# A change to a kernel

A Trainium2 kernel in raw Bass. Each change is traced through the code before it is run; then its result is given, and at the end why.

## The inputs

From the reference program:

~~~python
kernel_name = 'mk_gnn_ffn_d1_gnn_r8_0ffe34'
~~~

The reference program's inputs, by name, type and shape:

~~~text
x: float32 [6250, 256]
src: int32 [100000]
dst: int32 [100000]
L0_gnn_W: float32 [256, 256]
L0_gnn_att_src: float32 [8, 32]
L0_gnn_att_dst: float32 [8, 32]
L0_gnn_bias: float32 [256]
L0_gnn_ln_scale: float32 [256]
L0_gnn_ln_bias: float32 [256]
L0_ffn_W_gat: float32 [256, 16]
L0_ffn_att_src: float32 [4, 4]
L0_ffn_att_dst: float32 [4, 4]
L0_ffn_b_gat: float32 [16]
L0_ffn_ln_gamma: float32 [16]
L0_ffn_ln_beta: float32 [16]
L0_ffn_W1: float32 [4, 256, 512]
L0_ffn_b1: float32 [4, 512]
L0_ffn_W2: float32 [4, 512, 256]
L0_ffn_b2: float32 [4, 256]
L0_ffn_edge_index: int32 [2, 131072]
~~~

## The kernel

This version passes the check below. Parts that the changes do not touch are left out, as marked.

~~~python
import concourse.bass as bass
from concourse import mybir
from contextlib import ExitStack
N = 6250
T = 49
NP = T * 128
D = 256
BLK = 128
CH = 4
NSL = 4
CG = 8
RUN = 7
# ... lines 13 to 31 left out
def build(nc, x_d, src_d, dst_d, W_d, as_d, ad_d, bias_d, lns_d, lnb_d, Wg_d, gas_d, gad_d, bg_d, gam_d, bet_d,
# ... lines 33 to 37 left out
    X = mybir.AxisListType.X
    ctx = ExitStack()
    with ctx:
# ... lines 41 to 46 left out
        def sems(names):
            return [sem(n) for n in names.split()]
        flags = sb("flags", [1, 16], i32)
        g1, g2 = Graph(), Graph()
        g1.n, g1.E, g1.J, g1.H, g1.C = 1, 100000, 782, 8, 32
        g2.n, g2.E, g2.J, g2.H, g2.C = 2, 131072, 1024, 4, 4
        for q in (g1, g2):
# ... lines 54 to 60 left out
            q.P = q.R if q.n == 1 else 32
# ... lines 62 to 66 left out
            q.tab = sb(f"tab{q.n}", [128, (T + 1) * 2 * q.H])
# ... lines 68 to 72 left out
        J1, K1, NC1 = g1.J, g1.K, g1.NCH
# ... lines 74 to 76 left out
        FULL1 = g1.E // (RUN * BLK)
# ... lines 78 to 82 left out
        g1.dl = home[:, 1664:2448]
        g1.idx = idx1f[:, 0:NC1].bitcast(u32)
        g2.idx = sb("idx2", [128, 1136], u32)
        Y_d = nc.dram_tensor("Y", (25, 4, 128, 2 * D), f32).ap()
        big = sb("big", [128, (T + 1) * g1.R])
        x_f = sb("x_sb", [128, T * D])
        x_sb = x_f[:, :].rearrange("p (t d) -> p t d", d=D)
        acc1 = big[:, :].rearrange("p (t r) -> p t r", r=g1.R)
        acc2f = home[:, 2448:2448 + (T + 1) * g2.AR]
        acc2 = acc2f.rearrange("p (t r) -> p t r", r=g2.AR)
        xT = acc1
        early = sb("early", [128, 4608])
# ... lines 95 to 101 stand in the diff
        biasB, lnsB, lnbB = early[:, 3632:3888], early[:, 3888:4144], early[:, 4144:4400]
        Wx2 = sb("Wx2", [128, 2, 24])
        gatB = sb("gatB", [128, 2, 16])
        gB = sb("gB", [128, 3, 16])
        b2B = sb("b2B", [128, 4, D])
        b1c = sb("b1c", [128, 4, 4])
        iota = sb("iota", [128, 128])
        ident = sb("ident", [128, 128])
        ident16 = sb("ident16", [128, 128], b16)
        tri = sb("tri", [128, 128])
        ones = sb("ones", [128, 128])
# ... lines 113 to 124 left out
        rs1 = sb("rs1", [128, T])
        mv2 = sb("mv2", [128, T, 2])
        rs2 = sb("rs2", [128, T])
        nb1 = sb("nb1", [128, T])
        asall = sb("asall", [128, T, 8])
        mv3, rs3, nb3 = mv1, rs1, nb1
        Gb = sb("Gb", [128, NSL, CH, g1.R])
# ... lines 132 to 140 left out
        tab31f = early[:, 0:1200].bitcast(b16)
# ... lines 142 to 148 left out
        ad2 = big[:, T * g1.R:T * g1.R + 128].rearrange("p (c h) -> p c h", h=8)
        sums2 = [asall[:, :, :].rearrange("p t h -> p (t h)")[:, 160 * n:160 * n + 160].rearrange("p (c r) -> p c r", r=20)
# ... lines 151 to 154 left out
        me, mr, mx = (early[:, 768 * n:768 * n + 768].rearrange("p (s d) -> p s d", s=3) for n in range(3))
        mx3 = early[:, 2304:2816].rearrange("p (s d) -> p s d", s=2)
        hrow2 = early[:, 2816:3328].rearrange("p (s t r) -> p s t r", s=2, t=8)
        bias3, lnb3 = early[:, 4400:4528].bitcast(b16), early[:, 3632:3760].bitcast(b16)
        b3rest, b3part, b3row = Gb[:, 0, 0, 0:256], Gb[:, 1, 0, 0:128].bitcast(b16), Gb[:, 2, 0, 0:128].bitcast(b16)
        ones16 = sb("ones16", [128, 128], b16)
        pbank = [pb(f"pb{i}", [128, 512]) for i in range(8)]
# ... lines 162 to 171 left out
        dlT = tmp(8, f16, 448)
        run0, run0i, runT, runR = (big[:, 9216 + 128 * n:9216 + 128 * n + ROWS1] for n in range(4))
        run0i, runT, runR = (z.bitcast(i32) for z in (run0i, runT, runR))
# ... lines 175 to 185 stand in the diff
        bF2 = x_f[:, 1024:1536].bitcast(f16)
        msk = [x_f[:, 1536 + 512 * n:2048 + 512 * n].bitcast(f16) for n in range(3)]
        pos2, inc2, cnt2 = xtmp(3, f32), xtmp(4, f32), xtmp(5, f32)
# ... lines 189 to 243 left out
        pieces += [g1.tmf[:, 0:1024].bitcast(f32), iota16[:, 0:1024].bitcast(f32)]
# ... lines 245 to 259 left out
        tabO = early[:, 2640:2640 + 20 * T].rearrange("p (t r) -> p t r", r=20)
# ... lines 261 to 274 left out
                e.wait_ge(p_dn, len(downs) + pe_tiles.index((n, 1)) + 1)
            else:
                e.wait_ge(v_out, outs(n))
# ... lines 278 to 284 stand in the diff
        l_ta, l_tg = sems("l_ta1 l_ta2"), sems("l_tg1 l_tg2")
        xs = {n: sem("x_" + n) for n in ("v", "p", "z", "m", "go_p", "end_p")}
        l_g = sems("l_g0 l_g1 l_g2 l_g3")
        l_d1, s_dlT, v_oT, p_tp, a_w32, p_ad, v_z, a_ex, v_msg, p_sum, v_add = sems(
            "l_d1 s_dlT v_oT p_tp a_w32 p_ad v_z a_ex v_msg p_sum v_add")
        l_dr = sems("l_dr0 l_dr1")
        s_bF, v_mk, p_mk, s_dg, p_tot2, s_tm2, s_tails, s_base, p_ps, v_pk = sems(
            "s_bF v_mk p_mk s_dg p_tot2 s_tm2 s_tails s_base p_ps v_pk")
        s_lane, v_bv, a_av, p_pl, s_idx2 = sems("s_lane v_bv a_av p_pl s_idx2")
        l_x2 = sems("l_x2_0 l_x2_1 l_x2_2 l_x2_3 l_x2_4")
        s_xz, v_mid, a_mid, p_mid, g_mid, s_g, s_b3 = sems("s_xz v_mid a_mid p_mid g_mid s_g s_b3")
        s_self, a_self, s_start2, p_last = sems("s_self a_self s_start2 p_last")
        names2 = "v_st v_oh a_tw p_ad v_z a_ex v_ms p_sm v_wh v_ad"
        main2 = dict(zip(names2.split(), sems(" ".join(n + "2" for n in names2.split()))))
        main2["l_g"], main2["l_dr"] = sems("l_gg0 l_gg1 l_gg2"), sems("l_dq0 l_dq1")
        s_left, l_left, l_back = sems("s_left l_left l_back")
        xo = {n: sem("o_" + n) for n in ("d", "v", "p", "a", "go_p", "go_a", "end_p", "end_a")}
        p_d2, a_d2, l_d2 = sems("p_d2 a_d2 l_d2")
        l_w1, l_y = sems("l_w10 l_w11"), sems("l_y0 l_y1 l_y2")
        p_up, a_gel, p_dn, v_y = sems("p_up a_gel p_dn v_y")
        s_sc, a_sc, v_out, l_o = sems("s_sc a_sc v_out l_o")
        l_yr = sems("l_yr0 l_yr1 l_yr2 l_yr3 l_yr4 l_yr5")
        l_y2 = l_yr + l_x2[0:4] + l_dr + [l_wa]
# ... lines 308 to 312 left out
        def sort_order():
# ... lines 314 to 319 left out
            for w in range(2):
                yield 1500, [("row", w)]
# ... lines 322 to 344 left out
            due.append(spent)
            spent += cost
        FILL1 = (NG1 - 5) * CG
# ... lines 348 to 354 stand in the diff
        def ffn_order():
            def up(bi):
                for f in range(4):
# ... lines 358 to 392 left out
        def sp_ffn(sp, op):
# ... lines 394 to 402 left out
            if op[0] == "down":
                _, bi, j = op
                n = downs[(bi, j)]
                if n in stores:
# ... lines 407 to 410 left out
                    sp.dma_start(Y_d[ti // 2, ei, :, 0:k * D], Yb[sl][:, 0:k, :].rearrange("p t d -> p (t d)")).then_inc(l_y[sl], 16)
# ... lines 412 to 430 left out
        def sp_runs(sp, buf, ap, done):
            for lo, hi in ((0, 96), (96, FULL1)):
                sp.dma_start(buf[lo:hi, :], ap[lo * 896:hi * 896].rearrange("(p j) -> p j", j=896)).then_inc(done, 16)
            sp.dma_start(buf[FULL1:FULL1 + 1, 0:g1.E - 896 * FULL1], ap[896 * FULL1:g1.E].rearrange("(p j) -> p j", p=1)).then_inc(done, 16)
# ... lines 435 to 443 left out
        def sp_far(sp):
            reg = sp.alloc_register("sp_far")
            sp.load([reg], flags[0:1, 0:1])
            with sp.If_ne(reg, 0):
# ... lines 448 to 450 left out
                sp.dma_start(x_sb, g1.table.rearrange("(t p) r -> p t r", p=128)[:, :, 0:D]).then_inc(l_far, 16)
                sp.wait_ge(s_far, 2)
            sp.free_register(reg)
        def sync_program(sp):
# ... lines 455 to 457 left out
            sp.dma_start(x_sb[:, 0:12, :], xv[:, 0:12, :]).then_inc(l_x2[0], 16)
            sp.dma_start(Wt, W_d.rearrange("(k p) n -> p k n", p=128), **slow).then_inc(l_wa, 16)
            sp.dma_start(Wx1[:, :, 0:D], W_d.rearrange("(k p) n -> p k n", p=128), **slow).then_inc(l_wa, 16)
            for dst, srcap in ((attB[:, 0, :], as_d), (attB[:, 1, :], ad_d)):
                sp.dma_start(dst, srcap.rearrange("h c -> (h c)").partition_broadcast(128), **slow).then_inc(l_wa, 16)
            sp.dma_start(x_sb[:, 12:24, :], xv[:, 12:24, :]).then_inc(l_x2[1], 16)
            sp.wait_ge(s_stage, 2)
            sp_runs(sp, R1S, src_d, l_e1)
            for k in range(2, 4):
                sp.dma_start(x_sb[:, 12 * k:12 * k + 12, :], xv[:, 12 * k:12 * k + 12, :]).then_inc(l_x2[k], 16)
            sp.wait_ge(s_stage, 3)
            sp.dma_start(x_sb[0:N - 48 * 128, 48, :], x_d[48 * 128:N, :]).then_inc(l_x2[4], 16)
            rows_in = [(biasB, bias_d), (lnsB, lns_d), (lnbB, lnb_d), (gB[:, 0, :], bg_d), (gB[:, 1, :], gam_d), (gB[:, 2, :], bet_d)]
            for i in range(T):
                sp.wait_ge(a_hc, i + 1)
                sp.dma_start(g1.table[128 * i:128 * i + 128, :], hrow[i % 4]).then_inc(l_h[i % 4], 16)
# ... lines 474 to 478 left out
                if 11 <= i < 17:
                    sp.dma_start(rows_in[i - 11][0], rows_in[i - 11][1].partition_broadcast(128), **slow).then_inc(l_w, 16)
                if i == 17:
# ... lines 482 to 488 stand in the diff
            sp.wait_ge(s_dlT, 1)
            sp.dma_start(dlT_d.rearrange("(p k) n -> p (k n)", k=RUN), dlT[0:ROWS1, :]).then_inc(l_d1, 16)
            sp.wait_ge(l_d1, 16)
# ... lines 492 to 502 left out
            for k in range(4):
                sp.dma_start(x_sb[:, 12 * k:12 * k + 12, :], xv[:, 12 * k:12 * k + 12, :]).then_inc(l_x2[k], 16)
            sp.wait_ge(s_xz, 1)
            sp.dma_start(x_sb[0:N - 48 * 128, 48, :], x_d[48 * 128:N, :]).then_inc(l_x2[4], 16)
# ... lines 507 to 513 left out
            for g in range(len(GE)):
                n = GE[g] - GL[g] + 1
                sp.wait_ge(a_mid, a_at[("hc", g)])
                sp.dma_start(g2.table[128 * GL[g]:128 * GE[g] + 128, :].rearrange("(t p) r -> p t r", p=128),
                             hrow2[:, g % 2, 0:n, :]).then_inc(l_h[g % 2], 16)
# ... lines 519 to 521 left out
            with sp.If_ne(reg, 0):
                sp.wait_ge(l_h[0], 16 * 17)
                sp.wait_ge(l_h[1], 16 * 15)
# ... lines 525 to 537 left out
            def yload(n):
# ... lines 539 to 541 left out
                if n % NY < NW:
                    sp.dma_start(whole[n % NY].rearrange("p (e c) -> p e c", e=4)[:, :, 0:k * D],
                                 Y_d[n, :, :, 0:k * D].rearrange("e p c -> p e c")).then_inc(l_y2[n % NY], 16)
                else:
                    for ei in range(4):
                        sp.dma_start(pieces[4 * (n % NY - NW) + ei][:, 0:k * D], Y_d[n, ei, :, 0:k * D]).then_inc(l_y2[n % NY], 16)
# ... lines 548 to 551 left out
            for n in range(25):
# ... lines 553 to 556 left out
                if n < 24:
                    sp.dma_start(out_d[n * 256:n * 256 + 256, :].rearrange("(t p) d -> p t d", p=128),
                                 x_sb[:, 2 * n:2 * n + 2, :]).then_inc(l_o, 16)
                else:
                    sp.dma_start(out_d[48 * 128:N, :], x_sb[0:N - 48 * 128, 48, :]).then_inc(l_o, 16)
# ... lines 562 to 564 left out
        def sp_true_peaks(sp, q, flagged, ready):
# ... lines 566 to 568 left out
            with sp.If_ne(reg, 0):
                sp.wait_ge(s_ready, ready)
                sp.dma_start(q.asrc.rearrange("(t p) h -> p t h", p=128), asall[:, :, 0:q.H]).then_inc(l_ta[q.n - 1], 16)
# ... lines 572 to 600 left out
        def pool_program(g):
# ... lines 602 to 605 left out
            g.memset(ones[:, :], 1.0).then_inc(s_c, 1)
# ... lines 607 to 609 left out
            for out, op in ((ident, ALU.is_equal), (tri, ALU.is_gt), (ident16, ALU.is_equal)):
                g.affine_select(out=out[:, :], in_=ones[:, :], compare_op=op, fill=0.0, base=0, pattern=[[1, 128]],
                                channel_multiplier=-1).then_inc(s_c, 1)
            g.affine_select(out=rmask[:, :], in_=ones[:, 0:1], compare_op=ALU.is_gt, fill=0.0, base=N - 48 * 128,
# ... lines 614 to 616 left out
            for out, row in ((bias3, biasB), (lnb3, lnbB)):
                rest = row
                for n in range(3):
                    g.tensor_copy(b3part, rest).then_inc(*gb.one())
                    g.wait_ge(*gb.now())
                    g.tensor_scalar(out if n == 0 else b3row, b3part, ident[:, n:n + 1], None, ALU.mult).then_inc(*gb.one())
                    if n < 2:
                        g.tensor_tensor(b3rest, rest, b3part, ALU.subtract).then_inc(*gb.one())
                    g.wait_ge(*gb.now())
                    if n:
                        g.tensor_tensor(out, out, b3row, ALU.add).then_inc(*gb.one())
# ... lines 628 to 633 stand in the diff
                for k in range(CG):
                    c = i * CG + k
                    if i >= 4 and k % 2 == 0:
                        g.wait_ge(p_sum, (i - 4) * CG + k + 2)
                    g.indirect_dma_start(out=G1[i % 4][:, k, :], out_offset=None, in_=g1.table,
                                         in_offset=bass.IndirectOffsetOnAxis(ap=g1.idx[:, c:c + 1], axis=0)).then_inc(l_g[i % 4], 16)
            gc = Tick(s_g)
            g.wait_ge(s_xz, 2)
            for kind, n in mid_g:
                if kind == "n":
                    uh = acc1[:, n, 0:256].rearrange("p (h c) -> p h c", c=32)
                    g.tensor_tensor(uh, uh, rec1[:, n, :].unsqueeze(2).broadcast_to([128, 8, 32]), ALU.mult).then_inc(g_mid, 1)
                    continue
                mv, rs, last = (mv2, rs2, "ag") if kind == "p2" else (mv3, rs3, "g3")
# ... lines 648 to 652 left out
                g.tensor_scalar(rs[:, o].bitcast(i32), t.bitcast(i32), -0.5, 1597463007.0, ALU.mult, ALU.add).then_inc(*gc.one())
                g.tensor_scalar(h, t, -0.5, None, ALU.mult).then_inc(*gc.one())
                g.wait_ge(*gc.now())
                for step in range(3):
                    g.tensor_tensor(t, rs[:, o], rs[:, o], ALU.mult).then_inc(*gc.one())
# ... lines 658 to 662 left out
                    if step < 2 or kind == "p3":
                        g.tensor_tensor(rs[:, o], rs[:, o], t, ALU.mult).then_inc(*gc.one())
                        g.wait_ge(*gc.now())
                    else:
                        g.tensor_tensor(rs[:, o], rs[:, o], t, ALU.mult).then_inc(g_mid, 1)
                if kind == "p3":
                    g.tensor_scalar(t, mv[:, o, 0], -1.0, None, ALU.mult).then_inc(*gc.one())
                    g.wait_ge(*gc.now())
                    g.tensor_tensor(nb3[:, o], t, rs[:, o], ALU.mult).then_inc(g_mid, 1)
# ... lines 672 to 689 stand in the diff
                a.wait_ge(p_hot, turn_at(k))
                a.copy(CT[k % 2], hot_bank[:, 0:128]).then_inc(a_av, 1)
            if op[0] == "hot":
# ... lines 693 to 697 left out
        def a_ffn(a, op):
            if op[0] == "up" and op[3] == 1:
# ... lines 700 to 705 left out
                a.activation(hh[:, bi % 2, f, 0:nt * 128], pbank[b][:, 0:nt * 128], ACT.Gelu,
                             bias=b1c[:, ei, f:f + 1]).then_inc(a_gel, 1)
        def a_edges2(a, m, lo, hi, base, fill, tag):
            regs = [a.alloc_register(f"acr{tag}_{k}") for k in range(W2)]
            nf = 0
            def tables(i, u):
# ... lines 712 to 715 left out
                for k in range(u * CH, u * CH + CH):
                    t = a.copy(tabw[:, i % 2, 24 * k:24 * k + 24],
# ... lines 718 to 762 left out
        def scalar_program(a):
            a.wait_ge(s_c, 10)
            def deviations(k):
                lo, hi = xgroups[k]
                a.wait_ge(s_mv, k + 1)
                a.activation(rs1[:, lo:hi], mv1[:, lo:hi, 1], ACT.Sqrt, bias=epsc[:, :]).then_inc(a_rs, 1)
# ... lines 769 to 782 stand in the diff
            a.wait_ge(l_h[3], 16 * 12)
            for k in range(11):
                a.activation(big[:, 1200 * k:1200 * k + 1200], ones[:, 0:1].broadcast_to([128, 1200]), ACT.Copy,
                             scale=0.0).then_inc(a_rs, 1)
            reg = a.alloc_register("a_run")
            def first_halves(i):
                for n in runs_of(i):
                    a.load([reg], g1.tm[0:1, 128 * K1 + n:128 * K1 + n + 1])
# ... lines 791 to 793 left out
                    a.activation(tabr[n % RING], tab31f[:, bass.ds(o, 48)], ACT.Copy, scale=maskA[:, n:n + 1]).then_inc(a_tabA, 1)
                    a.activation(tabs[n % RING], tab31f[:, bass.ds(o + 48, 48)], ACT.Copy, scale=maskB[:, n:n + 1]).then_inc(a_tabA, 1)
# ... lines 796 to 798 left out
            for i in range(NG1 + 1):
                e = i - 1
                if i >= 1:
# ... lines 802 to 804 left out
                    a.copy(S1[:, e % 2, :, :].rearrange("p c n -> p (c n)"), pbank[0][:, :].bitcast(b16)).then_inc(a_w32, 1)
# ... lines 806 to 819 left out
            for kind, i in mid_a:
                u, g = acc1[:, i, 0:256], i
                if kind == "a1":
                    a.wait_ge(l_x2[i // 12], 32)
                    if i >= 3:
                        a.wait_ge(p_mid, p_at[("A", i - 3)])
                    a.activation(mx[:, i % 3, :], x_sb[:, i, :], ACT.Identity, scale=rs1[:, i:i + 1], bias=nb1[:, i:i + 1]).then_inc(a_mid, 1)
# ... lines 827 to 832 left out
                if kind == "f1":
# ... lines 834 to 839 left out
                    a.activation(mx3[:, i % 2, :], x_sb[:, i, :], ACT.Identity, scale=rs3[:, i:i + 1], bias=nb3[:, i:i + 1]).then_inc(a_mid, 1)
                if kind == "xt":
                    a.wait_ge(p_mid, p_at[("tr", i)])
                    a.copy(xT[:, i, 0:256], pbank[i % 2][:, 0:256]).then_inc(a_mid, 1)
                if kind == "hc":
                    a.wait_ge(p_mid, p_at[("ft", GE[g])])
                    if g >= 2:
                        a.wait_ge(l_h[g % 2], 16 * (13 - g % 2 + g // 2))
                    a.copy(hrow2[:, g % 2, 0:GE[g] - GL[g] + 1, 0:20], mid_F(g)[:, :, 0:20]).then_inc(a_mid, 1)
# ... lines 849 to 853 left out
            a.wait_ge(l_h[0], 16 * 17)
            a.wait_ge(l_h[1], 16 * 15)
# ... lines 856 to 865 left out
            a.activation(late_ct, late_ct, ACT.Sqrt, scale=1.0 / 16, bias=epsc[:, :]).then_inc(a_sc, 1)
# ... lines 867 to 869 left out
            for kind, q in out_a:
# ... lines 871 to 877 left out
                else:
                    a.wait_ge(p_dn, len(downs) + q + 1)
                    a.copy(x_sb[:, 2 * n + j, :], pbank[q % 2][:, 0:D]).then_inc(a_sc, 1)
# ... lines 881 to 895 left out
        def mid_order():
# ... lines 897 to 899 left out
            for k in range(200):
                row = [[], [], []]
# ... lines 902 to 953 left out
            return pbank[(7, 4)[i % 2]][:, 0:256]
        def mid_F(g):
            return pbank[2 + g % 2][:, 0:24 * (GE[g] - GL[g] + 1)].rearrange("p (t c) -> p t c", c=24)
# ... lines 957 to 975 stand in the diff
        def p_map_row(pe, q, made, value, banks):
            pe.wait_ge(made, value)
            for k in range(q.K):
                t = pe.matmul(pbank[banks[k // 4]][0:1, 128 * (k % 4):128 * (k % 4) + 128], tcn[:, k:k + 1], ident[:, :],
                              start=True, stop=True)
            t.then_inc(p_tm, 1)
        def p_peaks(pe, q, n):
            H = q.H
            pe.wait_ge(s_pk, 2 * n + 1)
            pe.transpose(pbank[4][0:2 * H, 0:128], small[:, 0:2 * H], ident[:, :]).then_inc(p_pk, 1)
            pe.wait_ge(s_pk, 2 * n + 2)
            pe.matmul(pbank[4][:, 128:128 + 2 * H], ones[0:2 * H, :], small[0:2 * H, 0:2 * H], start=True, stop=True).then_inc(p_pk, 1)
        def peak_views(q):
            H = q.H
            return (Sb[:, 0, 1, 0:1], Sb[:, 0, 1, 8:8 + H],
                    (x_f[:, 1024:] if q.n == 1 else early)[:, 0:q.NCH * H].rearrange("p (c h) -> p c h", h=H), Sb[:, 1, 0, :],
                    Sb[:, 2:4, :, :].rearrange("p s c n -> p (s c n)")[:, 0:H * 128].rearrange("p (h n) -> p h n", n=128))
        def p_true_peaks(pe, q, flagged, ready):
# ... lines 994 to 998 left out
            with pe.If_ne(reg, 0):
                pe.wait_ge(s_ready, ready)
                with pe.Fori(0, q.NCH) as i:
                    pe.wait_ge(xs["v"], 5)
                    for h in range(H):
                        pe.transpose(pbank[h // 4][:, 128 * (h % 4):128 * (h % 4) + 128], ZH[:, h, :], ident[:, :]).then_inc(xs["p"], 1)
# ... lines 1005 to 1011 left out
        def p_far_sources(pe, width):
            with pe.Fori(0, T) as t:
                pe.wait_ge(xo["v"], 3)
                pe.transpose(pbank[0][:, 0:128], farH, ident[:, :]).then_inc(xo["p"], 1)
# ... lines 1016 to 1021 left out
        def p_far_peaks(pe):
# ... lines 1023 to 1025 left out
            with pe.If_ne(reg, 0):
                with pe.Fori(0, 896) as j:
                    p_far_sources(pe, 8)
                    with pe.Fori(0, T) as t:
                        pe.wait_ge(xs["v"], 3)
                        for h in range(8):
                            pe.transpose(pbank[h // 4][:, 128 * (h % 4):128 * (h % 4) + 128], farPH[:, h, :], ident[:, :]).then_inc(xs["p"], 1)
# ... lines 1033 to 1037 left out
        def p_far(pe):
            reg = pe.alloc_register("p_far")
            pe.load([reg], flags[0:1, 0:1])
            with pe.If_ne(reg, 0):
                with pe.Fori(0, 896) as j:
                    p_far_sources(pe, 264)
                    with pe.Fori(0, T) as t:
                        pe.wait_ge(xo["v"], 2)
                        pe.transpose(pbank[0][:, 0:128], farH, ident[:, :]).then_inc(xo["p"], 1)
# ... lines 1047 to 1055 left out
        def p_left_sources(pe):
            with pe.Fori(0, T) as t:
                pe.wait_ge(xo["v"], 2)
                pe.transpose(pbank[0][:, 0:128], leftS, ident[:, :]).then_inc(xo["p"], 1)
# ... lines 1060 to 1065 left out
        def p_left_peaks(pe, ZH):
# ... lines 1067 to 1069 left out
            with pe.If_ne(reg, 0):
                with pe.Fori(0, J2) as j:
                    p_left_sources(pe)
                    with pe.Fori(0, T) as t:
                        pe.wait_ge(xs["v"], 3)
                        for h in range(4):
                            pe.transpose(pbank[0][:, 128 * h:128 * h + 128], ZH[:, h, :], ident[:, :]).then_inc(xs["p"], 1)
# ... lines 1077 to 1081 left out
        def p_left(pe):
# ... lines 1083 to 1085 left out
            with pe.If_ne(reg, 0):
                with pe.Fori(0, J2) as j:
                    p_left_sources(pe)
                    with pe.Fori(0, T) as t:
                        pe.wait_ge(xo["v"], 2)
                        pe.transpose(pbank[0][:, 0:128], leftS, ident[:, :]).then_inc(xo["p"], 1)
# ... lines 1092 to 1100 left out
        def p_sort(pe, op):
# ... lines 1102 to 1107 left out
            if op == ("offsets", 0):
                pe.wait_ge(s_dg, 1)
                pe.matmul(pbank[7][:, 0:2 * T], ones[:, :], dg.rearrange("p w b -> p (w b)"), start=True, stop=True).then_inc(p_tot2, 1)
# ... lines 1111 to 1141 left out
            if op[0] == "place":
                j = op[1]
                n, w = j % NB, j // HB
                A = Av[j // 4 % 4][:, j % 4 * 128:j % 4 * 128 + 128]
# ... lines 1146 to 1207 left out
                                p_ffn(pe, op)
                            nf += 1
        def tensor_program(pe):
# ... lines 1211 to 1226 stand in the diff
                if 1 <= i <= NG1:
                    pe.wait_ge(v_oT, i)
                    if i >= 2:
# ... lines 1230 to 1233 left out
                for k in range(CG):
                    c = (i - 2) * CG + k
                    if c >= 0:
# ... lines 1237 to 1243 left out
                        pe.matmul(sbank[m % 3][:, 0:g1.R], S1[:, i % 2, k, :], G1[(i - 2) % 4][:, k, :], start=c % RUN == 0,
# ... lines 1245 to 1259 left out
            for k in range(K2):
                n = min(128, NC2 - 128 * k)
                t = pe.transpose(pbank[5 + k // 4][0:n, 128 * (k % 4):128 * (k % 4) + 128], g2.dl[:, 128 * k:128 * k + n], ident[:, :])
                if k % 4 == 3 or k == K2 - 1:
# ... lines 1264 to 1270 stand in the diff
                    if i >= 2:
                        pe.wait_ge(v_mid, v_at[("u", i - 2)])
                    pe.matmul(mid_A(i), ident[:, :], mx[:, i % 3, :], start=True, stop=False)
                    pe.matmul(mid_A(i), ones16[:, :], bias3, start=False, stop=True).then_inc(p_mid, 1)
                if kind == "B":
# ... lines 1276 to 1278 left out
                    pe.matmul(mid_B(i), ident[:, :], x_sb[:, i, :], start=True, stop=False)
                    pe.matmul(mid_B(i), ones16[:, :], lnb3, start=False, stop=True).then_inc(p_mid, 1)
                if kind == "tr":
# ... lines 1282 to 1284 left out
                    for k in range(2):
                        t = pe.transpose(pbank[i % 2][:, k * 128:k * 128 + 128], mx3[:, i % 2, k * 128:k * 128 + 128], ident[:, :])
# ... lines 1287 to 1297 left out
            pe.matmul(pbank[7][:, 0:20], ident[:, LAST:LAST + 1].broadcast_to([128, 128]), acc2[:, T - 1, 0:20], start=True,
# ... lines 1299 to 1308 left out
            for q, (n, j) in enumerate(pe_tiles):
# ... lines 1310 to 1316 left out
                pe.matmul(pbank[q % 2][:, 0:D], ident[:, :], x_sb[:, 2 * n + j, :], start=False, stop=True).then_inc(p_dn, 1)
        def vector_program(v):
# ... lines 1319 to 1331 left out
            v.memset(x_sb[:, T - 1, :], 0.0).then_inc(s_stage, 1)
            def stats(j):
                if j % 12 == 0:
                    v.wait_ge(l_x2[j // 12], 16)
                v.bn_stats(bst[:, j, :], x_sb[:, j, :]).then_inc(*c.one())
            def whole_stats(j):
                v.wait_ge(*c.now())
                v.bn_aggr(mv1[:, j, :], bst[:, j, :]).then_inc(*((s_mv, 1) if j in XEND else c.one()))
            v.wait_ge(s_c, 10)
            for j in range(FIRST):
# ... lines 1342 to 1344 left out
            for w in range(2):
                v.tensor_tensor(fold, Wt, attB[:, w, :].unsqueeze(1).broadcast_to([128, 2, D]), ALU.mult).then_inc(*c.one())
                v.wait_ge(*c.now())
                t = v.tensor_reduce(Wx1[:, :, D + 8 * w:D + 8 * w + 8], fold.rearrange("p k (h c) -> p k h c", c=32), X, ALU.add)
                if w == 0:
                    t.then_inc(*c.one())
                    v.wait_ge(*c.now())
# ... lines 1352 to 1357 stand in the diff
                    stats(j)
# ... lines 1359 to 1374 stand in the diff
                    v.wait_ge(l_w, 16 * 10)
                    for w in range(2):
                        v.tensor_tensor(fold[:, :, 0:16], Wx2[:, :, 0:16], gatB[:, w, :].unsqueeze(1).broadcast_to([128, 2, 16]),
# ... lines 1378 to 1382 left out
                            t.then_inc(*c.one())
                            v.wait_ge(*c.now())
                        else:
# ... lines 1386 to 1391 stand in the diff
            finish_shift(v, c, g1)
            regs = [v.alloc_register(f"dvr_{k}") for k in range(CG)]
            def add(m):
                rg = 4 * (m // 4 % 2)
                if m % 4 == 0:
                    v.load(regs[rg:rg + 4], g1.tm[0:1, m:m + 4])
                if m == 0:
                    v.wait_ge(a_rs, 1 + len(xgroups) + 11)
# ... lines 1400 to 1402 left out
                o = v.snap(regs[rg + m % 4], min_val=0, max_val=(T - 1) * g1.R)
                for mask, tile in ((maskA, big[:, bass.ds(o, g1.R)]), (maskB, big[:, bass.ds(o + g1.R, g1.R)])):
                    v.scalar_tensor_tensor(tile, sbank[m % 3][:, 0:g1.R], mask[:, m:m + 1], tile, ALU.mult, ALU.add).then_inc(v_add, 1)
# ... lines 1406 to 1430 left out
            def messages(e, h):
# ... lines 1432 to 1435 left out
                v.tensor_tensor(hv, hv, G1[e % 4][:, o, 256:264].unsqueeze(3).broadcast_to([128, 2, 8, 32]), ALU.mult).then_inc(v_msg, 1)
# ... lines 1437 to 1461 left out
            v.memset(x_sb[:, T - 1, :], 0.0).then_inc(s_xz, 1)
# ... lines 1463 to 1466 left out
            for kind, i in mid_v:
# ... lines 1468 to 1481 left out
                if kind in ("p2", "p3"):
                    mv, rs, behind = (mv2, rs2, "ag") if kind == "p2" else (mv3, rs3, "g3")
# ... lines 1484 to 1488 left out
                    v.tensor_scalar(rs[:, o].bitcast(i32), t.bitcast(i32), -0.5, 1597463007.0, ALU.mult, ALU.add).then_inc(*c.one())
                    v.tensor_scalar(h, t, -0.5, None, ALU.mult).then_inc(*c.one())
                    v.wait_ge(*c.now())
                    for step in range(3):
                        v.tensor_tensor(t, rs[:, o], rs[:, o], ALU.mult).then_inc(*c.one())
# ... lines 1494 to 1502 left out
                    if kind == "p3":
                        v.scalar_tensor_tensor(nb3[:, o], mv[:, o, 0], -1.0, rs[:, o], ALU.mult, ALU.mult).then_inc(v_mid, 1)
# ... lines 1505 to 1510 left out
                if kind == "l1":
                    v.wait_ge(v_mid, v_at[("l0", i)])
                    v.wait_ge(p_mid, p_at[("B", i)])
                    v.scalar_tensor_tensor(x_sb[:, i, :], u, rs2[:, i:i + 1], mid_B(i), ALU.mult, ALU.add).then_inc(v_mid, 1)
                if kind == "mk":
                    v.wait_ge(v_mid, v_at[("l1", i)])
                    v.tensor_scalar(x_sb[:, i, :], x_sb[:, i, :], rmask[:, :], None, ALU.mult).then_inc(v_mid, 1)
                if kind == "t3":
                    v.wait_ge(v_mid, v_at[("mk" if i == T - 1 else "l1", i)])
                    v.bn_stats(bst[:, i, :], x_sb[:, i, :]).then_inc(v_mid, 1)
# ... lines 1521 to 1530 left out
            v.tensor_copy(asall[:, :, 0:4], acc2[:, 0:T, 16:20]).then_inc(*c.one())
# ... lines 1532 to 1542 left out
            v.tensor_tensor(zl, tab2[:, :, 0:4], lastB[:, 16:20].unsqueeze(1).broadcast_to([128, T, 4]), ALU.add).then_inc(*c.one())
# ... lines 1544 to 1551 left out
            for h in range(4):
                v.tensor_tensor(acc2[:, 0:T, 4 * h:4 * h + 4], acc2[:, 0:T, 4 * h:4 * h + 4],
                                acc2[:, 0:T, 16 + h:17 + h].broadcast_to([128, T, 4]), ALU.mult).then_inc(*c.one())
# ... lines 1555 to 1557 left out
            v.tensor_tensor(zl, zl, repeats[:, :].unsqueeze(2).broadcast_to([128, T, 4]), ALU.mult).then_inc(*c.one())
            v.wait_ge(*c.now())
            for h in range(4):
                v.tensor_tensor(prod[:, :, h, :], zl[:, :, h:h + 1].broadcast_to([128, T, 4]),
                                lastB[:, 4 * h:4 * h + 4].unsqueeze(1).broadcast_to([128, T, 4]), ALU.mult).then_inc(*c.one())
# ... lines 1563 to 1579 left out
            r1, m1, ct = late_r1, late_m1, late_ct
# ... lines 1581 to 1588 left out
            v.tensor_tensor(heads(hk), heads(acc2[:, 0:T, 0:16]), r1.unsqueeze(3).broadcast_to([128, T, 4, 4]), ALU.mult).then_inc(*c.one())
# ... lines 1590 to 1815 left out
        def v_far_column(v, S, Dd, jv, width):
# ... lines 1817 to 1823 left out
            with v.Fori(0, T) as t:
# ... lines 1825 to 1830 left out
                v.tensor_copy(farTab[:, width - 8:width], asall[:, bass.ds(tv, 1), :].rearrange("p c r -> p (c r)")).then_inc(xo["v"], 1)
# ... lines 1832 to 1841 left out
        def v_far_peaks(v):
# ... lines 1843 to 1846 left out
            with v.If_ne(reg, 0):
                v.memset(farD, 8191).then_inc(xs["m"], 1)
                v.memset(farS, 0).then_inc(xs["m"], 1)
                v.memset(g1.tab[:, :].rearrange("p (t w) -> p t w", w=16)[:, :, 8:16], -1e30).then_inc(xs["m"], 1)
# ... lines 1851 to 1854 left out
                with v.Fori(0, 896) as j:
                    v_far_column(v, farS, farD, v.snap(j, min_val=0, max_val=895), 8)
                    with v.Fori(0, T) as t:
# ... lines 1858 to 1863 left out
                        v.tensor_tensor(farPH, farH.unsqueeze(1).broadcast_to([128, 8, 128]),
                                        farG[:, 0:8].unsqueeze(2).broadcast_to([128, 8, 128]), ALU.add).then_inc(xs["v"], 1)
# ... lines 1866 to 1882 left out
        def v_far(v):
# ... lines 1884 to 1886 left out
            with v.If_ne(reg, 0):
# ... lines 1888 to 1894 left out
                with v.Fori(0, 896) as j:
                    v_far_column(v, lastS, lastD, v.snap(j, min_val=0, max_val=895), 264)
                    with v.Fori(0, T) as t:
# ... lines 1898 to 1912 left out
                        v.tensor_tensor(farM[:, 0:256].rearrange("p (h k) -> p h k", k=32), farG[:, 0:256].rearrange("p (h k) -> p h k", k=32),
                                        farM[:, 256:264].unsqueeze(2).broadcast_to([128, 8, 32]), ALU.mult).then_inc(xo["v"], 1)
# ... lines 1915 to 1984 left out
        def v_left(v):
# ... lines 1986 to 1988 left out
            with v.If_ne(reg, 0):
                v.wait_ge(l_back, 48)
                with v.Fori(0, J2) as j:
                    jv = v.snap(j, min_val=0, max_val=J2 - 1)
                    v_left_column(v, jv)
                    with v.Fori(0, T) as t:
# ... lines 1995 to 2009 left out
                        v.tensor_tensor(leftM[:, 0:16].rearrange("p (h k) -> p h k", k=4), leftG[:, 0:16].rearrange("p (h k) -> p h k", k=4),
                                        leftM[:, 16:20].unsqueeze(2).broadcast_to([128, 4, 4]), ALU.mult).then_inc(xo["v"], 1)
# ... lines 2012 to 2023 left out
                    v.wait_ge(xo["d"], 1)
                    v.sem_clear(xo["d"])
            v.free_register(reg)
# ... lines 2027 to 2033 stand in the diff
                v.tensor_tensor(sel2, ident2, ident[:, 64:64 + T], ALU.add).then_inc(*c.one())
                v.wait_ge(*c.now())
                v.memset(Z16[:, 48:49], 1.0).then_inc(*c.one())
# ... lines 2037 to 2059 left out
            if op == ("offsets", 0):
# ... lines 2061 to 2064 left out
                for h in range(2):
                    v.tensor_tensor_scan(inc2[:, HB * h:HB * h + HB], ones[:, 0:1].broadcast_to([128, HB]), cnt2[:, HB * h:HB * h + HB],
# ... lines 2067 to 2218 left out
            if op[0] == "lanes":
                v.wait_ge(p_hot, 1)
                v.tensor_tensor(lanes.rearrange("p (j n) -> p j n", j=16), pbank[7][:, 0:128].unsqueeze(1).broadcast_to([128, 16, 128]),
                                own.unsqueeze(2).broadcast_to([128, 16, 128]), ALU.mult).then_inc(s_lane, 1)
# ... lines 2223 to 2234 left out
            if op[0] == "decode":
                w, step = op[1], op[2]
                R, E, M, L, A, Q = (t.bitcast(i32) for t in dcd)
# ... lines 2238 to 2430 left out
~~~

## The check

Each version is built for the chip and then run in the instruction-level simulator with its race detector on. The run must end, and the outputs must be finite and agree with the reference within bounds. A version can fail by a data race, a semaphore race, a deadlock, NaN or inf, wrong values, a read of memory that it has not written, or a refusal by the build. The simulator fills memory that was never written with NaN and refuses most reads of bytes that still belong to an earlier tile.

## Change 1, to the kernel above

~~~diff
--- before.py
+++ after.py
@@ -95,7 +95,6 @@
         Wt = early[:, 0:512].rearrange("p (k d) -> p k d", k=2)
         attB = early[:, 512:1024].rearrange("p (k d) -> p k d", k=2)
         fold = early[:, 1024:1536].rearrange("p (k d) -> p k d", k=2)
-        xn = early[:, 1536:2048].rearrange("p (k d) -> p k d", k=2)
         xTb = [z.rearrange("p (k n) -> p k n", k=2) for z in (early[:, 2048:2304], early[:, 2304:2560], big[:, 9984:10240])]
         hrow = [early[:, 2560:2824], early[:, 2824:3088], big[:, 12288:12552], big[:, 12552:12816]]
         Wx1 = early[:, 3088:3632].rearrange("p (k d) -> p k d", k=2)
@@ -175,11 +174,11 @@
         maskA, maskB = acc2f[:, 656:656 + ROWS1], acc2f[:, 784:784 + ROWS1]
         tabr, tabs = ([acc2f[:, o + 24 * n:o + 24 + 24 * n].bitcast(b16) for n in range(RING)] for o in (912, 912 + 24 * RING))
         xv = x_d[0:48 * 128, :].rearrange("(t p) d -> p t d", p=128)
-        FIRST = 4
+        FIRST, MORE = 4, 3
         xgroups = [(0, FIRST), (FIRST, 10), (10, 20), (20, 34), (34, T)]
         XEND = [hi - 1 for _, hi in xgroups]
         def stats_by(i):
-            return min(FIRST + 2 * (i + 1), i + 20, T)
+            return min(FIRST + MORE * (i + 1), T)
         XDONE = [min(i for i in range(T) if stats_by(i) >= hi) for _, hi in xgroups]
         NB = 8
         src2, dst2 = g2.idx[:, 0:1024].bitcast(i32), xtmp(0, i32)
@@ -278,7 +277,7 @@
         l_e1, l_e2, l_w, p_tm, s_map1, s_map2, p_hot = sems("l_e1 l_e2 l_w p_tm s_map1 s_map2 p_hot")
         l_h = sems("l_h0 l_h1 l_h2 l_h3")
         s_c, s_v, s_stage, s_cnt, p_tot, s_flag, s_fold = sems("s_c s_v s_stage s_cnt p_tot s_flag s_fold")
-        a_rs, s_mv, s_nb, a_xn, p_tr, v_xT, p_ft, a_hc, v_tw = sems("a_rs s_mv s_nb a_xn p_tr v_xT p_ft a_hc v_tw")
+        a_rs, s_mv, s_nb, p_cm, p_tr, a_xT, p_ft, a_hc, a_td = sems("a_rs s_mv s_nb p_cm p_tr a_xT p_ft a_hc a_td")
         l_e1d, l_wa = sems("l_e1d l_wa")
         s_pk, p_pk, s_map, p_map, s_ready, s_tab = sems("s_pk p_pk s_map p_map s_ready s_tab")
         a_tabA, s_far, l_far, s_farp, l_farp = sems("a_tabA s_far l_far s_farp l_farp")
@@ -348,7 +347,7 @@
         sort_slots = [[] for _ in range(FILL1 + 1)]
         for step, t in zip(sort_steps, due):
             sort_slots[min(t * FILL1 // spent, FILL1)].extend(step)
-        LATE_FOLD = 48
+        LATE_FOLD = 28
         LEFT_AT = next(n for n, ops in enumerate(sort_slots) if ("left",) in ops) // CG
         def sort_at(n):
             return sort_slots[n] if n < len(sort_slots) else []
@@ -482,7 +481,7 @@
                     sp.dma_start(b2B[:, :, :].rearrange("p e d -> p (e d)"), b2_d.rearrange("e d -> (e d)").partition_broadcast(128),
                                  **slow).then_inc(l_w, 16)
             sp_far_peaks(sp)
-            sp.wait_ge(v_tw, T)
+            sp.wait_ge(a_td, T)
             sp.dma_start(src2, ei_d[0, :].rearrange("(p j) -> p j", j=J2)).then_inc(l_e2, 16)
             sp.dma_start(dst2, ei_d[1, :].rearrange("(p j) -> p j", j=J2)).then_inc(l_e2, 16)
             sp.dma_start(b1c[:, :, :], b1_d.rearrange("e (f p) -> p e f", p=128), **slow).then_inc(l_e2, 16)
@@ -628,6 +627,7 @@
                         g.wait_ge(*gb.now())
                     rest = b3rest
             g.wait_ge(s_map, 3)
+            g.wait_ge(s_fold, 3)
             for k in range(4):
                 g.wait_ge(l_h[k], 16 * (13 if k == 0 else 12))
             for i in range(NG1):
@@ -672,18 +672,24 @@
             g.wait_ge(l_h[0], 16 * 17)
             g.wait_ge(l_h[1], 16 * 15)
             g_edges2(g, main2, 0, ROUNDS, 0)
-        def a_features(a, q, i, m, rs, nb):
+        def a_features(a, q, i, rs):
             if i < T:
-                if m >= 2:
-                    a.wait_ge(p_tr, m - 1)
-                a.activation(xn[:, i % 2, :], x_sb[:, i, :], ACT.Identity, scale=rs[:, i:i + 1], bias=nb[:, i:i + 1]).then_inc(a_xn, 1)
-            if 0 <= i - 3 < T:
-                m3 = m - 3
-                a.wait_ge(p_ft, m3 + 1)
-                if m3 >= 4:
-                    a.wait_ge(l_h[m3 % 4], 16 * (m3 // 4))
-                a.copy(asall[:, m3, 0:8], pbank[2 + m3 % 3][:, 256:264])
-                a.copy(hrow[m3 % 4], pbank[2 + m3 % 3][:, 0:q.R]).then_inc(a_hc, 1)
+                a.wait_ge(p_tr, i + 1)
+                if i >= 3:
+                    a.wait_ge(p_ft, i - 2)
+                a.copy(xTb[i % 3], pbank[i % 2][:, 0:256].rearrange("p (k n) -> p k n", k=2)).then_inc(a_xT, 1)
+            if 0 <= i - 2 < T:
+                m2 = i - 2
+                row = pbank[2 + m2 % 3]
+                for k in range(len(xgroups)):
+                    if m2 == xgroups[k][0]:
+                        a.wait_ge(s_nb, k + 1)
+                a.wait_ge(p_ft, m2 + 1)
+                if m2 >= 4:
+                    a.wait_ge(l_h[m2 % 4], 16 * (m2 // 4))
+                a.activation(hrow[m2 % 4], row[:, 0:q.R], ACT.Copy, scale=rs[:, m2:m2 + 1]).then_inc(a_hc, 1)
+                a.activation(asall[:, m2, 0:8], row[:, 256:264], ACT.Copy, scale=rs[:, m2:m2 + 1])
+                a.activation(g1.tab[:, 16 * m2:16 * m2 + 8], row[:, 264:272], ACT.Copy, scale=rs[:, m2:m2 + 1]).then_inc(a_td, 1)
         def a_sort(a, op):
             if op[0] == "turn":
                 k = op[1]
@@ -769,14 +775,11 @@
             a.activation(rs1[:, 0:1], epsc[:, :], ACT.Sqrt).then_inc(a_rs, 1)
             a.wait_ge(a_rs, 1)
             deviations(0)
-            for i in range(T + 3):
+            for i in range(T + 2):
                 for k in range(1, len(xgroups)):
-                    if i == XDONE[k] + 1:
+                    if i == xgroups[k][0] + 1:
                         deviations(k)
-                for k in range(len(xgroups)):
-                    if i == xgroups[k][0]:
-                        a.wait_ge(s_nb, k + 1)
-                a_features(a, g1, i, i, rs1, nb1)
+                a_features(a, g1, i, rs1)
             a.wait_ge(s_map, 3)
             a.wait_ge(l_d1, 16)
             a.wait_ge(l_h[2], 16 * 12)
@@ -957,19 +960,24 @@
         def p_features(pe, q, Wx, i, m):
             M = q.F + 2 * q.H
             if i < T:
-                pe.wait_ge(a_xn, m + 1)
+                if i % 12 == 0:
+                    pe.wait_ge(l_x2[i // 12], 16)
                 if m >= 2:
-                    pe.wait_ge(v_xT, m - 1)
+                    pe.wait_ge(a_xT, m - 1)
                 for k in range(2):
-                    t = pe.transpose(pbank[m % 2][:, k * 128:k * 128 + 128], xn[:, i % 2, k * 128:k * 128 + 128], ident[:, :])
+                    t = pe.transpose(pbank[m % 2][:, k * 128:k * 128 + 128], x_sb[:, i, k * 128:k * 128 + 128], ident[:, :])
                 t.then_inc(p_tr, 1)
             if 0 <= i - 2 < T:
                 m2 = m - 2
-                pe.wait_ge(v_xT, m2 + 1)
+                pe.wait_ge(a_xT, m2 + 1)
                 if m2 == 0:
                     pe.wait_ge(s_fold, 1)
+                    for k in range(2):
+                        t = pe.matmul(pbank[7][:, 0:M], ones[:, :], Wx[:, k, :], start=k == 0, stop=k == 1)
+                    t.then_inc(p_cm, 1)
+                    pe.wait_ge(s_fold, 2)
                 if m2 >= 3:
-                    pe.wait_ge(v_tw, m2 - 2)
+                    pe.wait_ge(a_td, m2 - 2)
                 for k in range(2):
                     t = pe.matmul(pbank[2 + m2 % 3][:, 0:M], xTb[m2 % 3][:, k, :], Wx[:, k, :], start=k == 0, stop=k == 1)
                 t.then_inc(p_ft, 1)
@@ -1211,16 +1219,17 @@
             pe.wait_ge(s_c, 10)
             for i in range(T + 2):
                 p_features(pe, g1, Wx1, i, i)
-                if i == 10:
+                if i == 18:
                     pe.wait_ge(s_cnt, 1)
                     pe.matmul(pbank[7][:, 128:129], ones[:, :], small[:, 0:1], start=True, stop=True)
                     pe.matmul(pbank[7][:, 0:128], dF[:, 0:1].broadcast_to([128, 128]), ident[:, :], start=True, stop=True).then_inc(p_tot, 1)
-                if i == 24:
+                if i == 36:
                     pe.wait_ge(s_map, 1)
                     for k in range(RUN):
                         t = pe.transpose(pbank[5 + k // 4][:, k % 4 * 128:k % 4 * 128 + 128], sF[:, 128 * k:128 * k + 128], ident[:, :])
                         if k in (3, RUN - 1):
                             t.then_inc(p_map, 1)
+            pe.wait_ge(a_td, T)
             p_peaks(pe, g1, 0)
             p_far_peaks(pe)
             for i in range(NG1 + 2):
@@ -1264,7 +1273,7 @@
                     t.then_inc(p_d2, 1)
             pe.wait_ge(a_d2, 3)
             pe.wait_ge(s_b3, B3)
-            pe.wait_ge(s_fold, 2)
+            pe.wait_ge(s_fold, 3)
             for kind, i in mid_p:
                 if kind == "A":
                     pe.wait_ge(a_mid, a_at[("a1", i)])
@@ -1352,6 +1361,9 @@
                 else:
                     t.then_inc(s_fold, 1)
             rstd(v, c, mv1, rs1, nb1, 0, FIRST, 2)
+            v.wait_ge(p_cm, 1)
+            v.scalar_tensor_tensor(Wx1[:, :, :], pbank[7][:, 0:272].unsqueeze(1).broadcast_to([128, 2, 272]), -1.0 / D, Wx1[:, :, :],
+                                   ALU.mult, ALU.add).then_inc(s_fold, 1)
             for i in range(T + 4):
                 now = range(stats_by(i - 1), stats_by(i))
                 for j in now:
@@ -1359,16 +1371,6 @@
                 for k in range(1, len(xgroups)):
                     if i == XDONE[k] + 1:
                         rstd(v, c, mv1, rs1, nb1, xgroups[k][0], xgroups[k][1], k + 2)
-                if 0 <= i - 1 < T:
-                    m1 = i - 1
-                    v.wait_ge(p_tr, m1 + 1)
-                    if m1 >= 3:
-                        v.wait_ge(p_ft, m1 - 2)
-                    v.tensor_copy(xTb[m1 % 3], pbank[m1 % 2][:, 0:256].rearrange("p (k n) -> p k n", k=2)).then_inc(v_xT, 1)
-                if 0 <= i - 4 < T:
-                    m4 = i - 4
-                    v.wait_ge(a_hc, m4 + 1)
-                    v.tensor_copy(g1.tab[:, 16 * m4:16 * m4 + 8], pbank[2 + m4 % 3][:, 264:272]).then_inc(v_tw, 1)
                 for j in now:
                     whole_stats(j)
                 if i == LATE_FOLD:
@@ -1386,6 +1388,7 @@
                             t.then_inc(s_fold, 1)
                 v_index1(v, c, i)
             v.wait_ge(s_map, 3)
+            v.wait_ge(a_td, T)
             v.sem_inc(s_ready, 1)
             shift_table(v, c, g1, 0)
             v_far_peaks(v)
@@ -2027,7 +2030,7 @@
         def v_sort(v, c, op, tile_counts):
             ident2 = ident[:, 0:T]
             if op[0] == "keys":
-                v.wait_ge(v_tw, T)
+                v.wait_ge(a_td, T)
                 v.memset(Z16, 0.0).then_inc(*c.one())
                 v.tensor_copy(tri16, tri[:, :]).then_inc(*c.one())
                 v.scalar_tensor_tensor(selq, ident2, 2048.0, ident[:, 64:64 + T], ALU.mult, ALU.add).then_inc(*c.one())
~~~

### Trace

**Step 1. The hunks.**
1. `xn` (`early[:, 1536:2048]`) goes.
2. `MORE = 3`; `stats_by(i)` becomes `min(4 + 3*(i+1), 49)`, which moves `XDONE`.
3. Semaphores: `a_xn`, `v_xT`, `v_tw` out; `p_cm`, `a_xT`, `a_td` in.
4. `LATE_FOLD` 48 to 28.
5. SP waits `a_td` T before loading `src2`, `dst2`.
6. Pool adds a wait on `s_fold` 3.
7. `a_features`: ACT copies banks 0/1 to `xTb`, then evacuates banks 2 to 4 to `hrow`, `asall`, `g1.tab`, scaled by `rs1`.
8. ACT loop is T+2 long; `deviations(k)` at `xgroups[k][0] + 1`.
9. `p_features` transposes raw `x_sb`, adds a column-sum matmul into bank 7 and waits for `s_fold` 2.
10. PE count step 10 to 18, map step 24 to 36; `a_td` T before `p_peaks`; later `s_fold` 3.
11. Vector centres `Wx1`, loses its two copies, and waits `a_td` T after the loop and in `keys`.

**Step 2. The arithmetic.** `ones` as stationary with both `Wx[:, k, :]` halves gives every partition the column sum over 256 rows. `Wx1 + colsum * (-1/D)` is the centred weight, so x times it equals (x − mean) times the old weight. Scaling by `rs` finishes the normalisation. The attention columns are linear in `Wt`, so centring columns 256:272 is equally right. Padding rows are zero: zero times a finite reciprocal deviation is zero, as before. The values agree up to rounding.

**Step 3. Are the new operands legal?** The column sum has 272 fp32 columns, under one bank's 512. The `scalar_tensor_tensor` takes one PSUM tensor (bank 7, broadcast over k) and one SBUF tensor; the Trainium skill's PSUM page allows at most one PSUM tensor input. `Wx1` is `early[:, 3088:3632]`, 544 columns, hence [128, 2, 272]. `ACT.Copy` with a [128,1] scale already occurs for `tabr`. `hrow` has 264 columns, matching `row[:, 0:q.R]`. The `asall` and tab slices are 8 wide on both sides.

**Step 4. Order around `Wx1`.** The folds end with `s_fold` 1; PE waits for it, sums, increments `p_cm`. Vector waits `p_cm` 1, which puts PE's read and Vector's earlier writes behind it, updates in place and gives `s_fold` 2. PE waits for 2 before the real matmul. Bank 7 is next written at i = 18, after that same wait, so Vector's read is finished.

**Step 5. First trips: can this cycle?** PE i=0 and 1 need `l_x2[0]` 16 and put tiles 0 and 1 in banks 0 and 1. ACT needs `s_mv` 1, from the first four stats, then copies tiles 0 and 1 (`a_xT` 2). PE i=2 needs `a_xT` 1, transposes tile 2, then needs `a_xT` 1 and `s_fold` 1 and sums. Vector, after `rstd` for group 0 (its deviation is issued before ACT's loop), takes `p_cm`. ACT i=2 needs `p_tr` 3, `s_nb` 1, `p_ft` 1. Everything is available without a cycle.

**Step 6. Buffer reuse.** Bank m%2: PE m=2 waits `a_xT` 1, m=30 waits 29, m=48 waits 47, each the copy of tile m−2. `xTb[i % 3]`: ACT i=3 waits `p_ft` 1, i=48 waits 46, tile i−3. Banks 2 to 4: PE m2=3 waits `a_td` 1, m2=48 waits 46; `a_td` is on ACT's last read of the row, and ACT is strict FIFO. `hrow`: m2=4 waits `l_h[0]` 16, m2=48 waits `l_h[0]` 192, its twelfth store. ACT's later clearing of `big` covers `xTb[2]`; its last reader is matmul 47, and ACT has waited `p_ft` 49.

**Step 7. Statistics pace.** Groups end at 4, 10, 20, 34, 49. `XDONE` for k=1..4 is 1, 5, 9, 14, so Vector's `rstd` calls fall at its i = 2, 6, 10, 15. ACT deviations fall at its i = 5, 11, 21, 35. Group 1: ACT 5 needs `s_mv` 2 from Vector 1; ACT 6 (m2=4) needs `s_nb` 2 from Vector 2. Group 4: `s_mv` 5 comes at Vector 14, the deviation at ACT 35, and `s_nb` 5 is needed at ACT 36. At i = −1 `stats_by` gives 4, so no tile is skipped.

**Step 8. Does moving the PE side steps cause a deadlock?** If `rstd` waits for its deviation, as the argument k+2 suggests, Vector 10 needs ACT 21, which needs `p_tr` 21, thus PE past its `s_cnt` wait at 18. So `s_cnt` must come from Vector's i ≤ 9. Its line is in `v_index1`, left out. In the old code PE stopped at 10 with `p_tr` 11, so `s_cnt` came by Vector 11; only 10 and 11 would be fatal. The printed lines do not show such a placement.

The wait on `p_tot` was at Vector 9 or later, because old PE 10 needed `v_xT` 9. PE 18 now needs only `s_nb` 3, given at Vector 6, so that closes. For `s_map`, ACT 35 needs `p_tr` 35, and PE stops only at 36; Vector 15 is then free. The `p_map` wait was at Vector 23 or later, past 15. This also closes.

**Step 9. `LATE_FOLD` at 28.** It needs `l_w` 160. The printed row loads sit at SP i = 11 to 17, needing `a_hc` 18, ACT i = 19, which Vector has already served. The late fold's increment is now the third, and Pool and PE wait for 3, which Vector reaches without either of those waits.

**Step 10. `x_sb` readers.** PE now reads it directly and waits `l_x2[i // 12]` 16; tile 48 uses `l_x2[4]`, whose load follows `s_stage` 3 and so the memset of the last tile. SP's overwrite waits `a_td` 49: ACT then has `p_tr` 49, and `s_nb` 5 after all `bn_stats`. The reloads raise `l_x2` only later.

**Step 11. Vector running ahead.** Without `p_tr`, Vector's index steps may run earlier than PE and ACT. The scratch they write is in left-out lines. After the loop `a_td` T guards `g1.tab`, `asall` and the peaks scratch; `keys` has the same wait. PE's own `a_td` T protects bank 4, which ACT still reads, before `p_peaks`.

**Step 12. Weighing.** No printed line carries a fault. The riskiest new access is the in-place centring of `Wx1` through bank 7; `pe.wait_ge(s_fold, 2)` closes it. The remaining doubt is the unseen place of `s_cnt`, a hang if it is at Vector 10 or 11, and early index scratch, a race. The forecast is a pass.

Verdict before the run: it passes the check (chance of passing: 82 in 100).

### Result

The version passed the check. It also gave the right result on a Trainium2 chip.

## Why change 1 passed

A near version failed with a data race:

~~~text
RaceCondition: Single-core race (core 0)
WRITE(early) without proper synchronization with prior op READ(early) which is DVE instruction #147, but this WRITE is only synchronized with DVE instructions through #143. The current op is SDMA packets on SWDGE queue 0 (qPoolDynamic) engines 0,1,2,3,4,5,6,7,8,9,10,11,12,13,14,15 (#16 on engine 0).
Prior Instruction I-11062 : DVE TensorReduce wait:S[s_v]>=123 out=[dt.float32@Wx2_set+20:[[48, 128], [24, 2], [1, 4]]] in=[dt.float32@early_set+1024:[[4608, 128], [256, 2], [4, 4], [1, 4]]] op=AluOpType.add axis=AxisListType.X  update:S[s_fold]++1
[cut]
~~~

From that version to this one:

~~~diff
--- before.py
+++ after.py
@@ -96,5 +96,4 @@
         attB = early[:, 512:1024].rearrange("p (k d) -> p k d", k=2)
         fold = early[:, 1024:1536].rearrange("p (k d) -> p k d", k=2)
-        xn = early[:, 1536:2048].rearrange("p (k d) -> p k d", k=2)
         xTb = [z.rearrange("p (k n) -> p k n", k=2) for z in (early[:, 2048:2304], early[:, 2304:2560], big[:, 9984:10240])]
         hrow = [early[:, 2560:2824], early[:, 2824:3088], big[:, 12288:12552], big[:, 12552:12816]]
@@ -349,5 +348,5 @@
         for step, t in zip(sort_steps, due):
             sort_slots[min(t * FILL1 // spent, FILL1)].extend(step)
-        LATE_FOLD = 48
+        LATE_FOLD = 28
         LEFT_AT = next(n for n, ops in enumerate(sort_slots) if ("left",) in ops) // CG
         def sort_at(n):
@@ -629,4 +628,5 @@
                     rest = b3rest
             g.wait_ge(s_map, 3)
+            g.wait_ge(s_fold, 3)
             for k in range(4):
                 g.wait_ge(l_h[k], 16 * (13 if k == 0 else 12))
~~~

The easiest place to break is the late fold. Its reduce reads `fold`, which is `early[:, 1024:1536]`, and the near version's Pool gathers write `early` too, through `G1`, whose layout is left out. The message decides it: SWDGE writes `early` ordered only through DVE #143, which does not cover #147, the `TensorReduce` that reads `early_set+1024` and increments `s_fold`.

In the kernel before the change, Vector copied every tile. `hrow` 48 needed the copy for tile 48, made at Vector i = 49, after the fold at 48 on a FIFO queue. So Pool's `l_h` waits, which need all 49 stores, also covered the fold. Now ACT makes those copies and scales the rows. The `l_h` counts therefore say nothing of Vector's late fold, and the near version's `s_map` wait did not cover it either.

This version adds `g.wait_ge(s_fold, 3)` before the first gather. The third increment is on the last late reduce itself, so both reduces are complete. `LATE_FOLD = 28` brings that increment earlier; it orders nothing across engines. That value without the wait, and the wait with 48, are not run. The required loads do not depend on Pool's gathers, so the wait closes no cycle in the printed lines.

The trace in hindsight. The forecast was right. Steps 4 to 7 decided it: the folded matrix, buffer reuse and statistics pace recount correctly, including `l_h[0]` 192 for m2 = 48 and `XDONE` 1, 5, 9, 14. Step 9 showed only that Pool's wait for `s_fold` 3 can be met; it never asked which bytes that wait protects, and step 12 named bank 7 and `Wx1` as the riskiest place instead. Steps 8 and 11 left the position of `s_cnt` and the index scratch open on left-out lines; the run showed neither a hang nor a race there, and the chip gave the right result.

To carry over. When work moves from one engine to another, list every wait that had covered the first engine's other accesses only through that work, and check that each reuse of the memory is still ordered after the last reader, by that reader's own semaphore or through other waits that follow it.
